# A change to a kernel

A Trainium2 kernel in Tile for eight cores. Each change is traced through the code before it is run; then its result is given, and at the end why.

## The inputs

From the reference program:

~~~python
kernel_name = 'mk_seq_preln_d1_jaxref_r8_008e20'
~~~

The reference program's inputs, by name, type and shape, before any split over the cores:

~~~text
L0_attn_x: bfloat16 [32, 256, 128]
L0_attn_W_in: bfloat16 [512, 128]
L0_attn_conv_w: bfloat16 [256, 1, 4]
L0_attn_conv_b: bfloat16 [256]
L0_attn_W_gate: bfloat16 [96, 256]
L0_attn_W_delta: bfloat16 [256, 64]
L0_attn_delta_bias: bfloat16 [256]
L0_attn_A_log: bfloat16 [256, 16]
L0_attn_D: bfloat16 [256]
L0_attn_W_out: bfloat16 [128, 256]
L0_ffn_gate_w: bfloat16 [8, 128]
L0_ffn_w_gate: bfloat16 [8, 128, 176]
L0_ffn_w_up: bfloat16 [8, 128, 176]
L0_ffn_w_down: bfloat16 [8, 176, 128]
L0_ffn_sw_gate: bfloat16 [128, 352]
L0_ffn_sw_up: bfloat16 [128, 352]
L0_ffn_sw_down: bfloat16 [352, 128]
~~~

## The kernel

This version passes the check below.

~~~python
import numpy as np
import ml_dtypes
import concourse.bass as bass
from concourse import mybir
from concourse.kernels.custom_comms.mesh import tile_mesh_allgather_device
ALU = mybir.AluOpType
AF = mybir.ActivationFunctionType
BF = mybir.dt.bfloat16
F32 = mybir.dt.float32
AX = mybir.AxisListType.X
CORES = ("core_a", "core_b", "hbm")
GROUPS = [list(range(8))]
H2 = 2
NG = 2
S = 16
E = 8
FE = 176
NF = E * FE
NSH = 352
def input_shard_spec():
    return {"L0_attn_x": (CORES, None, None)}
def kernel(tc, ins, outs):
    nc = tc.nc
    out = outs[0][:, :, :]
    V, G, A, PE, SP = nc.vector, nc.gpsimd, nc.scalar, nc.tensor, nc.sync
    I = {k[3:]: v[(slice(None),) * len(v.shape)] for k, v in ins.items()}
    x_d = I["attn_x"]
    cst = np.zeros((128, 192), np.float32)
    cst[:, :128] = np.eye(128)
    cst[:, 128:] = np.tile(np.eye(64), (2, 1))
    cst_d = nc.inline_tensor(cst.astype(ml_dtypes.bfloat16), name="cst")
    with (
        tc.tile_pool(name="w", bufs=1) as wp,
        tc.tile_pool(name="act", bufs=1) as ap,
        tc.tile_pool(name="rot", bufs=2) as rp,
        tc.tile_pool(name="dr", bufs=1, space=bass.MemoryType.DRAM) as dp,
        tc.tile_pool(name="psx", bufs=2, space=bass.MemoryType.PSUM) as px,
        tc.tile_pool(name="psm", bufs=3, space=bass.MemoryType.PSUM) as pm,
        tc.tile_pool(name="psy", bufs=1, space=bass.MemoryType.PSUM) as py,
    ):
        def mm_bank(name, dt=F32, cols=512):
            return pm.tile([128, cols], dt, name=name, tag="mm")
        xt = [wp.tile([128, 4, 128], BF, name=f"x{g}") for g in range(NG)]
        xgd = x_d.rearrange("n (t b) d -> (n t) (b d)", b=4)
        cs = wp.tile([128, 192], BF, name="cs")
        ident = cs[:, :128]
        win = wp.tile([128, 4, 128], BF, name="win")
        cw = wp.tile([128, 2, 4], BF, name="cw")
        wg_ = wp.tile([96, 256], BF, name="wgate")
        wd_ = wp.tile([128, 2, 64], BF, name="wdelta")
        cols = wp.tile([128, 3, 2], BF, name="cols")
        alog = wp.tile([128, 2, S], BF, name="alog")
        wo_ = wp.tile([128, 256], BF, name="wout")
        gw_ = wp.tile([8, 128], BF, name="gw")
        SP.dma_start(out=xt[0][:].rearrange("p b d -> p (b d)"), in_=xgd[:128])
        A.dma_start(out=cs[:], in_=cst_d[:, :])
        SP.dma_start(out=win[:], in_=I["attn_W_in"].rearrange("(a p) d -> p a d", p=128))
        A.dma_start(out=cw[:], in_=I["attn_conv_w"].rearrange("(a p) o k -> p a (o k)", p=128))
        SP.dma_start(out=alog[:], in_=I["attn_A_log"].rearrange("(a p) s -> p a s", p=128))
        SP.dma_start(out=xt[1][:].rearrange("p b d -> p (b d)"), in_=xgd[128:])
        SP.dma_start(out=wg_[:], in_=I["attn_W_gate"])
        SP.dma_start(out=wd_[:], in_=I["attn_W_delta"].rearrange("(a p) r -> p a r", p=128))
        SP.dma_start(out=gw_[:], in_=I["ffn_gate_w"])
        SP.dma_start(out=wo_[:], in_=I["attn_W_out"])
        for i, nm_ in enumerate(("attn_conv_b", "attn_delta_bias", "attn_D")):
            G.dma_start(out=cols[:, i], in_=I[nm_].rearrange("(a p) -> p a", p=128))
        xr = wp.tile([128, 4, 2, 128], BF, name="xr")
        wg = wp.tile([128, 14 * 128], BF, name="wg")
        wu = wp.tile([128, 14 * 128], BF, name="wu")
        wdn = wp.tile([128, 14, 128], BF, name="wdn")
        def load_late():
            SP.dma_start(out=xr[:].rearrange("p n c d -> p n (c d)"), in_=x_d.rearrange("n (t c) d -> t n (c d)", c=2))
            SP.dma_start(out=wu[:, :NF].rearrange("d (e f) -> d e f", e=E),
                         in_=I["ffn_w_up"].rearrange("e d f -> d e f"))
            SP.dma_start(out=wu[:, NF:NF + NSH], in_=I["ffn_sw_up"])
            for j in range(11):
                for e, z in segs[j]:
                    if z is not None:
                        lo = max(128 * j, e * FE)
                        hi = min(128 * j + 128, (e + 1) * FE)
                        SP.dma_start(out=wuz[:, z, lo - 128 * j:hi - 128 * j],
                                     in_=I["ffn_w_up"][e, :, lo - e * FE:hi - e * FE])
            SP.dma_start(out=wg[:, :NF].rearrange("d (e f) -> d e f", e=E),
                         in_=I["ffn_w_gate"].rearrange("e d f -> d e f"))
            SP.dma_start(out=wg[:, NF:NF + NSH], in_=I["ffn_sw_gate"])
            SP.dma_start(out=wdn[:, :11, :], in_=I["ffn_w_down"].rearrange("e f d -> (e f) d")
                         .rearrange("(j p) d -> p j d", p=128))
            SP.dma_start(out=wdn[:, 11:13, :], in_=I["ffn_sw_down"][:256].rearrange("(j p) d -> p j d", p=128))
            SP.dma_start(out=wdn[:96, 13, :], in_=I["ffn_sw_down"][256:])
        xnT = [ap.tile([128, 2, 259], BF, name=f"xnT{g}") for g in range(NG)]
        u = [ap.tile([128, 2, 2, 256], BF, name=f"u{g}") for g in range(NG)]
        so = [ap.tile([128, 2, 2, 256], BF, name=f"so{g}") for g in range(NG)]
        dl = [ap.tile([128, 2, 2, 256], BF, name=f"dl{g}") for g in range(NG)]
        du = [ap.tile([128, 2, 2, 256], BF, name=f"du{g}") for g in range(NG)]
        duT = [ap.tile([128, 4, 2, 128], BF, name=f"duT{g}") for g in range(NG)]
        dgb = [ap.tile([128, 4, S, 64], BF, name=f"dgb{g}") for g in range(NG)]
        cbc = [ap.tile([128, 2, S, 256], BF, name=f"cbc{g}") for g in range(NG)]
        yg = [ap.tile([128, 2, 256], BF, name=f"yg{n}") for n in range(4)]
        NFB = 20
        fb = [ap.tile([128, 2, 2, 256], BF, name=f"fb{i}") for i in range(NFB)]
        bT = [ap.tile([128, 4, S], BF, name=f"bT{g}") for g in range(NG)]
        npow = wp.tile([128, 4], F32, name="npow")
        colf = wp.tile([128, 3, 2], F32, name="colf")
        wint = wp.tile([128, 4, 256], BF, name="wint")
        wot = wp.tile([128, 2, 128], BF, name="wot")
        wbc = wp.tile([128, 2, 32], BF, name="wbc")
        wz = wp.tile([128, 2, 256], BF, name="wz")
        nega = wp.tile([128, 2, S], F32, name="nega")
        ddiag = wp.tile([128, 2, 128], BF, name="ddiag")
        def ln_stats(src, nb):
            st = rp.tile([128, nb, 6], F32, name="st")
            mv = rp.tile([128, nb, 2], F32, name="mv")
            for b in range(nb):
                V.bn_stats(out=st[:, b, :], in_=src[:, b, :])
            for b in range(nb):
                V.bn_aggr(out=mv[:, b, :], in_=st[:, b, :])
            ve = rp.tile([128, nb], F32, name="ve")
            V.tensor_scalar(out=ve[:], in0=mv[:, :, 1], scalar1=1e-5, scalar2=None, op0=ALU.add)
            rs = rp.tile([128, nb], F32, name="rs")
            G.tensor_tensor(out=rs[:], in0=ve[:], in1=npow[:, :nb], op=ALU.pow)
            return mv, rs
        def normalise(dst, src, mv, rs, nb, eng):
            if eng is A:
                nm = rp.tile([128, nb], F32, name="nm")
                V.scalar_tensor_tensor(out=nm[:], in0=mv[:, :, 0], scalar=-1.0, in1=rs[:], op0=ALU.mult, op1=ALU.mult)
            for b in range(nb):
                if eng is A:
                    A.activation(dst[:, b, :], src[:, b, :], AF.Identity, scale=rs[:, b:b + 1], bias=nm[:, b:b + 1])
                else:
                    V.tensor_scalar(out=dst[:, b, :], in0=src[:, b, :], scalar1=mv[:, b, 0:1], scalar2=rs[:, b:b + 1],
                                    op0=ALU.subtract, op1=ALU.mult)
        wout = wp.tile([128, 2, 128], BF, name="woutT")
        gwc = wp.tile([128, 2, 8], BF, name="gwc")
        wog = wp.tile([128, 2, 2, 8], BF, name="wog")
        xrT = wp.tile([128, 4, 2, 128], BF, name="xrT")
        segs = []
        nsplit = 0
        for j in range(11):
            e0 = (128 * j) // FE
            e1 = (128 * j + 127) // FE
            if e0 == e1:
                segs.append([(e0, None)])
            else:
                segs.append([(e0, nsplit), (e1, nsplit + 1)])
                nsplit += 2
        wuz = wp.tile([128, nsplit, 128], BF, name="wuz")
        gh = wp.tile([8, 2, 128], BF, name="gh")
        def prep_router_rows():
            gs = wp.tile([8, 1], F32, name="gs")
            V.tensor_reduce(out=gs[:], in_=gw_[:], axis=AX, op=ALU.add)
            V.tensor_scalar(out=gs[:], in0=gs[:], scalar1=1.0 / 128, scalar2=None, op0=ALU.mult)
            gf = wp.tile([8, 128], F32, name="gf")
            V.tensor_scalar(out=gf[:], in0=gw_[:], scalar1=gs[:], scalar2=None, op0=ALU.subtract)
            V.tensor_copy(out=gh[:, 0, :], in_=gf[:])
            V.tensor_tensor(out=gh[:, 1, :], in0=gf[:], in1=gh[:, 0, :], op=ALU.subtract)
        def prep_router_T():
            pt = bank("pd", "pt1", BF)
            for i in range(2):
                PE.transpose(pt[:, 256 + 8 * i:264 + 8 * i], gh[:, i, :], ident[:8, :8])
            for a in range(2):
                PE.transpose(pt[:, a * 128:(a + 1) * 128], wo_[:, a * 128:(a + 1) * 128], ident)
            return pt
        def prep_router_evac(pt):
            V.tensor_copy(out=gwc[:], in_=pt[:, 256:272].rearrange("p (i e) -> p i e", i=2))
            V.tensor_copy(out=wout[:], in_=pt[:, :256].rearrange("p (a h) -> p a h", a=2))
        def prep_router():
            prep_router_rows()
            yield
            ptr = prep_router_T()
            yield
            prep_router_evac(ptr)
        def prep_late():
            pw = mm_bank("pw")
            for a in range(2):
                for i in range(2):
                    PE.matmul(pw[:, a * 8:a * 8 + 8], wo_[:, a * 128:(a + 1) * 128], gwc[:, i, :], start=(i == 0), stop=(i == 1))
            yield
            for a in range(2):
                V.tensor_copy(out=wog[:, a, 0, :], in_=pw[:, a * 8:a * 8 + 8])
            for a in range(2):
                V.tensor_tensor(out=wog[:, a, 1, :], in0=pw[:, a * 8:a * 8 + 8], in1=wog[:, a, 0, :], op=ALU.subtract)
            for n in range(4):
                px_ = mm_bank("pxr", BF, 1024)
                for c in range(2):
                    PE.transpose(px_[:, c * 128:(c + 1) * 128], xr[:, n, c, :], ident)
                A.copy(xrT[:, n].rearrange("p c t -> p (c t)"), px_[:, :256])
                yield
        def spread_b(eng, g, s0, s1, bs=range(4)):
            n = s1 - s0
            for b in bs:
                eng.tensor_tensor(out=dgb[g][:, b, s0:s1],
                                  in0=cs[:, 128:].unsqueeze(1).broadcast_to([128, n, 64]),
                                  in1=bT[g][:, b, s0:s1].unsqueeze(2).broadcast_to([128, n, 64]), op=ALU.mult)
        def quarter(t, b):
            return t.rearrange("p q (t b) -> p b (q t)", b=4)[:, b, :]
        zero = wp.tile([128, 512], BF, name="zero")
        def bank(tag, name, dt=F32):
            pool, bufs = {"mm": (pm, 3), "x": (px, 2), "y": (py, 2), "pd": (py, 1)}[tag]
            return pool.tile([128, 512 if dt is F32 else 1024], dt, name=name, tag=tag, bufs=bufs)
        def input_stage():
            V.memset(zero[:], 0.0)
            V.memset(npow[:], -0.5)
            wps = bank("pd", "warm")
            def warm(n):
                for _ in range(n):
                    PE.matmul(wps[:], zero[:, :128], zero[:], start=True, stop=True)
            warm(9)
            G.memset(xnT[0][:, :, 0:3], 0.0)
            G.memset(xnT[1][:, :, 0:3], 0.0)
            for i in range(8):
                G.memset(fb[i][:, :, :, 0:1], 0.0)
            G.memset(wg[:, NF + NSH:], 0.0)
            G.memset(wu[:, NF + NSH:], 0.0)
            G.memset(wdn[96:, 13, :], 0.0)
            A.activation(nega[:], alog[:], AF.Exp)
            dmy = rp.tile([128, 1], F32, name="dmy")
            A.activation(dmy[:], zero[:, 0:1], AF.Silu)
            cwf = rp.tile([128, 2, 4], F32, name="cwf")
            dg = []
            for a in range(2):
                d_ = rp.tile([128, 4, 128], BF, name="dgk")
                dg.append(d_)
            def wint_diag(a):
                for k in range(4):
                    V.tensor_scalar(out=dg[a][:, k, :], in0=ident, scalar1=cwf[:, a, k:k + 1], scalar2=None, op0=ALU.mult)
            def wint_mm(a):
                ps = bank("mm", "ps_wint")
                PE.matmul(ps[:], win[:, a, :], dg[a][:].rearrange("p k h -> p (k h)"), start=True, stop=True)
                return ps[:].rearrange("p (k h) -> p k h", k=4)
            tp = bank("y", "tpx", BF)
            def to_hidden(g, xn):
                o = tp[:, 512 * g:512 * g + 512]
                for b in range(4):
                    PE.transpose(o[:, b * 128:(b + 1) * 128], xn[:, b, :], ident)
                (A.copy if g == 0 else V.tensor_copy)(xnT[g][:, :, 3:].rearrange("p q (t b) -> p q b t", b=4),
                                                      o.rearrange("p (b q t) -> p q b t", b=4, q=2))
            mv0, rs0 = ln_stats(xt[0], 4)
            V.tensor_copy(out=cwf[:], in_=cw[:])
            wint_diag(0)
            G.tensor_copy(out=colf[:], in_=cols[:])
            G.tensor_scalar(out=nega[:], in0=nega[:], scalar1=-1.0, scalar2=0.0, op0=ALU.mult, op1=ALU.add)
            pt2 = bank("y", "pt2", BF)
            for a in range(2):
                PE.transpose(pt2[:, 512 + a * 128:512 + (a + 1) * 128], win[:, 2 + a, :], ident)
            pw0 = wint_mm(0)
            A.copy(wint[:, :, 0:128], pw0)
            warm(2)
            xn0 = rp.tile([128, 4, 128], BF, name="xn", bufs=1)
            normalise(xn0, xt[0], mv0, rs0, 4, V)
            to_hidden(0, xn0)
            wint_diag(1)
            pw1 = wint_mm(1)
            A.copy(wint[:, :, 128:256], pw1)
            for a in range(2):
                PE.transpose(pt2[:64, a * 128:(a + 1) * 128], wd_[:, a, :], ident)
            for a in range(2):
                PE.transpose(pt2[:, 256 + a * 96:256 + a * 96 + 96], wg_[:, a * 128:(a + 1) * 128], ident[:96, :96])
            wdt = wp.tile([64, 256], BF, name="wdt")
            A.copy(wdt[:], pt2[:64, :256])
            mv1, rs1 = ln_stats(xt[1], 4)
            G.memset(wuz[:], 0.0)
            for i in range(8, NFB):
                G.memset(fb[i][:, :, :, 0:1], 0.0)
            conv(0, 0, "x")
            conv_act(0, 0)
            V.tensor_copy(out=wot[:], in_=pt2[:, 512:768].rearrange("p (a h) -> p a h", a=2))
            V.tensor_copy(out=wbc[:], in_=pt2[:, 256:448].rearrange("p (a h) -> p a h", a=2)[:, :, 64:96])
            psd = bank("mm", "psd")
            for a in range(2):
                PE.matmul(psd[:, a * 256:(a + 1) * 256], wg_[:64, a * 128:(a + 1) * 128], wdt[:], start=True, stop=True)
            V.tensor_copy(out=wz[:], in_=psd[:].rearrange("p (a h) -> p a h", a=2))
            conv(0, 1, "x")
            conv_act(0, 1)
            xn1 = rp.tile([128, 4, 128], BF, name="xn", bufs=1)
            normalise(xn1, xt[1], mv1, rs1, 4, V)
            to_hidden(1, xn1)
            warm(2)
            for a in range(2):
                V.tensor_scalar(out=ddiag[:, a, :], in0=ident, scalar1=colf[:, 2, a:a + 1], scalar2=None, op0=ALU.mult)
            delta(0, "x")
            pb, pc = bc_mm(0)
            conv(1, 0, "mm")
            conv(1, 1, "mm")
            bc_evac(0, pb, pc)
            spread_b(V, 0, 0, 2)
            spread_b(G, 0, 4, 8)
            softplus(0)
            delta_u(0, 0)
            spread_b(V, 0, 2, 4)
            transpose_du(0, 0, "pd")
            spread_b(G, 0, 8, 10)
            load_late()
        pus = {}
        def conv(g, a, tag):
            pu = bank(tag, "pu")
            for k in range(4):
                PE.matmul(pu[:], wint[:, k, a * 128:(a + 1) * 128], xnT[g][:, :, k:k + 256],
                          start=(k == 0), stop=(k == 3))
            pus[g, a] = pu
        def conv_act(g, a):
            A.activation(u[g][:, a].rearrange("p q t -> p (q t)"), pus.pop((g, a))[:], AF.Silu, bias=colf[:, 0, a:a + 1])
        pzs = {}
        def delta(g, tag, ms=(0, 1)):
            for m in ms:
                pz = bank(tag, "pz")
                for a in range(2):
                    PE.matmul(pz[:], wz[:, a, m * 128:(m + 1) * 128], u[g][:, a].rearrange("p q t -> p (q t)"),
                              start=(a == 0), stop=(a == 1))
                pzs[g, m] = pz
        def delta_u(g, m):
            V.tensor_tensor(out=du[g][:, m], in0=dl[g][:, m], in1=u[g][:, m], op=ALU.mult)
        def softplus(g, ms=(0, 1)):
            for m in ms:
                A.activation(dl[g][:, m].rearrange("p q t -> p (q t)"), pzs[g, m][:], AF.Softplus, bias=colf[:, 1, m:m + 1])
        def bc_mm(g):
            pc = bank("mm", "pc")
            for a in range(2):
                PE.matmul(pc[:S, :], wbc[:, a, 16:32], u[g][:, a].rearrange("p q t -> p (q t)"), start=(a == 0), stop=(a == 1))
            pb = bank("mm", "pb")
            for b in range(4):
                for a in range(2):
                    PE.matmul(pb[:, b * S:(b + 1) * S], quarter(u[g][:, a], b), wbc[:, a, :16],
                              start=(a == 0), stop=(a == 1))
            return pb, pc
        def bc_evac(g, pb, pc):
            csb = rp.tile([S, 2, 256], BF, name="csb")
            V.tensor_copy(out=csb[:], in_=pc[:S, :].rearrange("p (q t) -> p q t", q=2))
            V.tensor_copy(out=bT[g][:], in_=pb[:, :64].rearrange("p (b s) -> p b s", b=4))
            cdr = dp.tile([2, S, 256], BF, name=f"cdr{g}")
            SP.dma_start(out=cdr[:, :, :].rearrange("q s t -> s q t"), in_=csb[:])
            for i in range(4):
                for q in range(2):
                    SP.dma_start(out=cbc[g][:, q, 4 * i:4 * i + 4],
                                 in_=cdr[q, 4 * i:4 * i + 4].unsqueeze(0).broadcast_to([128, 4, 256]))
        def outgate(g, tags=("mm", "mm")):
            for a in range(2):
                po = bank(tags[a], "po")
                PE.matmul(po[:], wot[:, a, :], xnT[g][:, :, 3:], start=True, stop=True)
                A.activation(so[g][:, a].rearrange("p q t -> p (q t)"), po[:], AF.Silu)
        def transpose_du(g, a, tag):
            td = bank(tag, "td", BF)
            for b in range(4):
                PE.transpose(td[:, b * 128:(b + 1) * 128], quarter(du[g][:, a], b), ident)
            V.tensor_copy(out=duT[g][:, :, a, :], in_=td[:, :512].rearrange("p (b h) -> p b h", b=4))
        def first_group():
            yield
            delta_u(0, 1)
            yield
            transpose_du(0, 1, "pd")
            yield
            for s0 in (10, 12, 14):
                spread_b(G, 0, s0, s0 + 2)
                yield
                yield
            yield from prep_router()
        def second_group():
            conv_act(1, 0)
            conv_act(1, 1)
            outgate(0, ("mm", "pd"))
            yield
            yield
            yield
            pb, pc = bc_mm(1)
            yield
            bc_evac(1, pb, pc)
            outgate(1)
            yield
            for m in range(2):
                delta(1, "mm", (m,))
                yield
            softplus(1)
            hold[0] = False
            todo = [(V, s0, b0) for s0 in (0, 2) for b0 in (0, 2)] + [(G, s0, b0) for s0 in range(4, 16, 2) for b0 in (0, 2)]
            def piece(i):
                e, s0, b0 = todo[i]
                spread_b(e, 1, s0, s0 + 2, (b0, b0 + 1))
            for i in (4, 5, 6):
                piece(i)
                yield
            for m in range(2):
                delta_u(1, m)
            piece(7)
            yield
            for a in range(2):
                transpose_du(1, a, "mm")
                piece(8 + a)
                yield
            late = prep_late()
            for i in (0, 1, 2, 3, 10, 11, 12, 13, 14, 15):
                piece(i)
                next(late, None)
                yield
            for _ in late:
                yield
        hold = [False]
        fs = {}
        def exps(g):
            for a in range(2):
                for sp in range(8):
                    i = a * 8 + sp
                    f = fb[(16 * g + i) % NFB]
                    for s in range(2):
                        A.activation(f[:, :, s, 1:], dl[g][:, a, :, 1:], AF.Exp,
                                     scale=nega[:, a, 2 * sp + s:2 * sp + s + 1])
                        fs[g, a, sp] = f
                        yield
        chunks = [(n, a, sp) for a in range(2) for sp in range(8) for n in range(2)]
        chunks += [(n, a, sp) for n in (2, 3) for a in range(2) for sp in range(8)]
        K = len(chunks)
        xbs, chs, yps = {}, {}, {}
        def emit_x(k):
            n, a, sp = chunks[k]
            g, q = divmod(n, 2)
            xb = px.tile([128, 2, 256], F32, name="xb", tag="x")
            for b in range(4):
                PE.matmul(xb[:].rearrange("p s (t b) -> p s b t", b=4)[:, :, b, :], duT[g][64 * q:64 * q + 64, b, a, :],
                          dgb[g][64 * q:64 * q + 64, b, 2 * sp:2 * sp + 2, :], start=True, stop=True)
            xbs[k] = xb
        def emit_scan(k):
            n, a, sp = chunks[k]
            g, q = divmod(n, 2)
            hs = rp.tile([128, 2, 256], BF, name="hs", bufs=5)
            V.tensor_tensor_scan(out=hs[:].rearrange("p s t -> p (s t)"),
                                 data0=fs[g, a, sp][:, q].rearrange("p s t -> p (s t)"),
                                 data1=xbs.pop(k)[:].rearrange("p s t -> p (s t)"),
                                 initial=0.0, op0=ALU.mult, op1=ALU.add)
            ch = rp.tile([128, 2, 256], BF, name="ch", bufs=5)
            (V if k >= K - 2 or (k < 32 and k % 5 == 2) else G).tensor_tensor(out=ch[:], in0=hs[:], in1=cbc[g][:, q, 2 * sp:2 * sp + 2], op=ALU.mult)
            chs[k] = ch
        def emit_y(k):
            n, a, sp = chunks[k]
            g, q = divmod(n, 2)
            if sp == 0:
                yps[n, a] = py.tile([128, 256], F32, name="yp", tag="y", bufs=2)
                PE.matmul(yps[n, a][:], ddiag[:, a, :], u[g][:, a, q, :], start=True, stop=False)
            ch = chs.pop(k)
            for s in range(2):
                PE.matmul(yps[n, a][:], ident, ch[:, s, :], start=False, stop=(sp == 7 and s == 1))
        def emit_yg(k):
            n, a, sp = chunks[k]
            if sp == 7:
                g, q = divmod(n, 2)
                V.tensor_tensor(out=yg[n][:, a], in0=yps.pop((n, a))[:], in1=so[g][:, a, q], op=ALU.mult)
        def stage_c(n, fast):
            ygc = yg[n][:].rearrange("p a (t c) -> p a c t", c=2)
            def project(dst, close, part=(0, 1, 2)):
                for i in part:
                    for c in range(2):
                        if i == 0:
                            PE.matmul(dst[:, c, :], ident, xr[:, n, c, :], start=(c == 0), stop=False)
                        else:
                            PE.matmul(dst[:, c, :], ygc[:, i - 1, c, :], wout[:, i - 1, :], start=False,
                                      stop=(close and c == 1 and i == 2))
            def logits(dst, part=(0, 1, 2)):
                for k in part:
                    for c in range(2):
                        for i in range(2):
                            lhs, rhs = (xrT[:, n, c, :], gwc[:, i, :]) if k == 0 else (ygc[:, k - 1, c, :], wog[:, k - 1, i, :])
                            PE.matmul(dst[:, c * 8:c * 8 + 8], lhs, rhs, start=(k == 0 and c == 0 and i == 0),
                                      stop=(k == 2 and c == 1 and i == 1))
            pp = mm_bank("p1")
            p1 = pp[:, :256].rearrange("p (b d) -> p b d", b=2)
            pl = mm_bank("pl")[:, :16]
            if fast:
                project(p1, True, (0, 1))
                logits(pl, (0, 1))
                yield
                project(p1, True, (2,))
                logits(pl, (2,))
            else:
                project(p1, True)
                logits(pl)
            plv = pl.rearrange("p (b e) -> p b e", b=2)
            if fast:
                x1, lr = p1, plv
            else:
                x1 = rp.tile([128, 2, 128], F32, name="x1")
                lr = rp.tile([128, 2, 8], F32, name="lr")
                A.copy(x1[:], p1)
                A.copy(lr[:], plv)
                yield
            yield
            mv, rs = ln_stats(x1, 2)
            mx = rp.tile([128, 2, 8], F32, name="mx")
            for b in range(2):
                V.max(out=mx[:, b, :], in_=lr[:, b, :])
            mk = rp.tile([128, 2, 8], F32, name="mk")
            V.tensor_tensor(out=mk[:], in0=lr[:], in1=mx[:, :, 1:2].broadcast_to([128, 2, 8]), op=ALU.is_ge)
            yield
            if n < 2:
                yield
            ls = rp.tile([128, 2, 8], F32, name="ls")
            for b in range(2):
                V.tensor_scalar(out=ls[:, b, :], in0=lr[:, b, :], scalar1=mx[:, b, 0:1], scalar2=rs[:, b:b + 1],
                                op0=ALU.subtract, op1=ALU.mult)
            th = rp.tile([128, 2, 8], F32, name="th")
            A.activation(th[:], ls[:], AF.Tanh, scale=0.5)
            xn = rp.tile([128, 2, 128], BF, name="xn2")
            normalise(xn, x1, mv, rs, 2, V if fast else A)
            yield
            tp = mm_bank("tp2", BF, 1024)
            for b in range(2):
                PE.transpose(tp[:, b * 128:(b + 1) * 128], xn[:, b, :], ident)
            xT = rp.tile([128, 256], BF, name="xT")
            if not fast:
                A.copy(xT[:], tp[:, :256])
            om = rp.tile([128, 2, 8], F32, name="om")
            V.tensor_scalar(out=om[:], in0=th[:], scalar1=-1.0, scalar2=1.0, op0=ALU.mult, op1=ALU.add)
            V.reciprocal(out=om[:], in_=om[:])
            if fast:
                V.tensor_copy(out=xT[:], in_=tp[:, :256])
            ee = rp.tile([128, 2, 2, 8], F32, name="ee")
            V.scalar_tensor_tensor(out=ee[:, 1], in0=om[:], scalar=-0.5, in1=mk[:], op0=ALU.add, op1=ALU.mult)
            V.tensor_scalar(out=ee[:, 0], in0=om[:], scalar1=-0.5, scalar2=None, op0=ALU.add)
            if not fast:
                yield
            zz = rp.tile([128, 2, 2], F32, name="zz")
            V.tensor_reduce(out=zz[:], in_=ee[:], axis=AX, op=ALU.add)
            den = rp.tile([128, 2], F32, name="den")
            V.scalar_tensor_tensor(out=den[:], in0=zz[:, 0, :], scalar=1e-20, in1=zz[:, 1, :], op0=ALU.mult, op1=ALU.add)
            rd = rp.tile([128, 2], F32, name="rd")
            V.reciprocal(out=rd[:], in_=den[:])
            cm = rp.tile([128, 2, 8], BF, name="cm")
            V.scalar_tensor_tensor(out=cm[:], in0=ee[:, 1], scalar=2.5, in1=rd[:].unsqueeze(2).broadcast_to([128, 2, 8]),
                                   op0=ALU.mult, op1=ALU.mult)
            yield
            sgs, ups = {}, {}
            xc = rp.tile([128, 8, 256], BF, name="xc", bufs=2)
            hT = rp.tile([128, 14, 256], BF, name="hT")
            pds = []
            def start_down():
                pds.append(bank("pd", "pd")[:, :256].rearrange("p (c d) -> p c d", c=2))
                project(pds[0], False)
            def gate(jp):
                pg = mm_bank("pg")
                for i in range(2):
                    j = 2 * jp + i
                    PE.matmul(pg[:, i * 256:(i + 1) * 256], wg[:, j * 128:(j + 1) * 128], xT[:], start=True, stop=True)
                sg = rp.tile([128, 512], BF, name="sg", bufs=7)
                A.activation(sg[:], pg[:], AF.Silu)
                sgs[jp] = sg
            def up(jp, evac, tag="mm"):
                pu = bank(tag, "pup")
                for i in range(2):
                    j = 2 * jp + i
                    o = pu[:, i * 256:(i + 1) * 256]
                    if j >= 11:
                        PE.matmul(o, wu[:, j * 128:(j + 1) * 128], xT[:], start=True, stop=True)
                    else:
                        for z_, (e, z) in enumerate(segs[j]):
                            w = wu[:, j * 128:(j + 1) * 128] if z is None else wuz[:, z, :]
                            PE.matmul(o, w, xc[:, e, :], start=(z_ == 0), stop=(z_ == len(segs[j]) - 1))
                if evac:
                    us = rp.tile([128, 512], BF, name="us", bufs=3)
                    A.copy(us[:], pu[:])
                    pu = us
                ups[jp] = pu
            def glu(jp):
                V.tensor_tensor(out=hT[:, 2 * jp:2 * jp + 2, :].rearrange("p j t -> p (j t)"), in0=sgs.pop(jp)[:], in1=ups.pop(jp)[:], op=ALU.mult)
            def down(c, jps):
                for jp in jps:
                    for j in (2 * jp, 2 * jp + 1):
                        PE.matmul(pds[0][:, c, :], hT[:, j, c * 128:(c + 1) * 128], wdn[:, j, :], start=False,
                                  stop=(j == 11 and c == 1))
            if fast:
                gate(6)
                gate(0)
                up(6, False, "x")
                start_down()
                glu(6)
                def comb(e, tag):
                    pcb = bank(tag, "pcb")
                    for i in range(2):
                        for c in range(2):
                            PE.matmul(pcb[:, (2 * i + c) * 128:(2 * i + c + 1) * 128],
                                      cm[:, c, e + i:e + i + 1].broadcast_to([128, 128]), ident, start=True, stop=True)
                    V.tensor_tensor(out=xc[:, e:e + 2, :], in0=xT[:].unsqueeze(1).broadcast_to([128, 2, 256]),
                                    in1=pcb[:].rearrange("p (e t) -> p e t", e=2), op=ALU.mult)
                def down2(jp):
                    for c in range(2):
                        down(c, (jp,))
                comb(0, "x")
                comb(2, "y")
                gate(1)
                up(0, False, "x")
                glu(0)
                comb(4, "y")
                gate(2)
                up(1, False, "y")
                glu(1)
                comb(6, "x")
                gate(3)
                up(2, False, "y")
                glu(2)
                gate(4)
                down2(6)
                up(3, True, "x")
                gate(5)
                up(4, False, "x")
                up(5, True, "y")
                glu(4)
                glu(3)
                glu(5)
                for jp in (0, 1, 2, 4, 3, 5):
                    down2(jp)
            else:
                tcm = mm_bank("tcm", BF, 1024)
                for c in range(2):
                    PE.transpose(tcm[:8, c * 128:(c + 1) * 128], cm[:, c, :], ident)
                cmT = rp.tile([8, 256], BF, name="cmT")
                A.copy(cmT[:], tcm[:8, :256])
                cmd = dp.tile([8, 256], BF, name=f"cmd{n}")
                SP.dma_start(out=cmd[:], in_=cmT[:])
                cmb = rp.tile([128, 8, 256], BF, name="cmb", bufs=1)
                SP.dma_start(out=cmb[:], in_=cmd[:, :].unsqueeze(0).broadcast_to([128, 8, 256]))
                gate(6)
                gate(0)
                yield
                up(6, True)
                gate(1)
                gate(2)
                yield
                glu(6)
                gate(3)
                yield
                gate(4)
                gate(5)
                for e in (3, 4, 5, 6, 7):
                    G.tensor_tensor(out=xc[:, e:e + 1], in0=xT[:].unsqueeze(1), in1=cmb[:, e:e + 1], op=ALU.mult)
                for e0, e1 in ((0, 3),):
                    V.tensor_tensor(out=xc[:, e0:e1], in0=xT[:].unsqueeze(1).broadcast_to([128, e1 - e0, 256]),
                                    in1=cmb[:, e0:e1], op=ALU.mult)
                yield
                up(0, True)
                up(1, True)
                yield
                for jp in (2, 4):
                    up(jp, True)
                    up(jp + 1, True)
                    glu(jp - 2)
                    glu(jp - 1)
                    yield
                start_down()
                glu(4)
                glu(5)
                for c in range(2):
                    down(c, (6, 0))
                yield
                for c in range(2):
                    down(c, (1, 2, 3))
                yield
                for c in range(2):
                    down(c, (4, 5))
            res = rp.tile([128, 2, 128], BF, name="res")
            A.copy(res[:], pds[0])
            every = rp.tile([128, 8, 256], BF, name="every", bufs=1)
            tile_mesh_allgather_device(tc, every[:], res[:].rearrange("p c d -> p (c d)"), "R p f -> S p R f",
                                       replica_groups=GROUPS)
            SP.dma_start(out=out.rearrange("(r n) (t c) d -> n t r (c d)", n=4, c=2)[n], in_=every[:])
        def run(gen):
            for _ in gen:
                pass
        ET = mybir.EngineType
        with tc.manual_schedule(engines={ET.DVE, ET.Activation, ET.PE, ET.Pool}):
            input_stage()
            ex0, ex1 = exps(0), exps(1)
            def step(gen, n):
                for _ in range(n):
                    next(gen, None)
            step(ex0, 4)
            emit_x(0)
            BURST = 6
            side = []
            starts = {0: [first_group()], BURST: [second_group()], 34: [stage_c(0, False)], 38: [stage_c(1, False)], 51: [stage_c(2, False)]}
            LAG = 3
            for k in range(K):
                if k + 1 < K:
                    emit_x(k + 1)
                if k == BURST:
                    hold[0] = True
                if not hold[0]:
                    for _ in range(2):
                        if next(ex0, True) is True:
                            next(ex1, None)
                if k < K:
                    emit_scan(k)
                if k >= LAG:
                    emit_y(k - LAG)
                if k >= LAG + 1:
                    emit_yg(k - LAG - 1)
                side += starts.get(k, [])
                for gen in list(side):
                    try:
                        next(gen)
                    except StopIteration:
                        side.remove(gen)
            last = stage_c(3, True)
            for k in range(K - LAG, K):
                if k == K - 1:
                    next(last)
                emit_y(k)
            emit_yg(K - 1)
            while next(last, True) is None:
                for gen in side:
                    next(gen, None)
            for gen in side:
                run(gen)
~~~

## The check

Each version is built for the chip and then run in the instruction-level simulator with its race detector on. The run must end, and the outputs must be finite and agree with the reference within bounds. A version can fail by a data race, a semaphore race, a deadlock, NaN or inf, wrong values, a read of memory that it has not written, or a refusal by the build. The simulator fills memory that was never written with NaN and refuses most reads of bytes that still belong to an earlier tile. Tile gives a tile its slot at its first write; tiles of one tag take their slots in the order in which the code first writes them, while other ready work may be reordered; a deadlock over slots is found when the kernel is built.

## Change 1, to the kernel above

~~~diff
--- before.py
+++ after.py
@@ -279,15 +279,14 @@
                 V.tensor_scalar(out=ddiag[:, a, :], in0=ident, scalar1=colf[:, 2, a:a + 1], scalar2=None, op0=ALU.mult)
             delta(0, "x")
             pb, pc = bc_mm(0)
+            softplus(0)
+            delta_u(0, 0)
+            transpose_du(0, 0, "pd", evac=False)
             conv(1, 0, "mm")
-            conv(1, 1, "mm")
             bc_evac(0, pb, pc)
             spread_b(V, 0, 0, 2)
+            transpose_evac(0, 0)
             spread_b(G, 0, 4, 8)
-            softplus(0)
-            delta_u(0, 0)
-            spread_b(V, 0, 2, 4)
-            transpose_du(0, 0, "pd")
             spread_b(G, 0, 8, 10)
             load_late()
         pus = {}
@@ -337,12 +336,20 @@
                 po = bank(tags[a], "po")
                 PE.matmul(po[:], wot[:, a, :], xnT[g][:, :, 3:], start=True, stop=True)
                 A.activation(so[g][:, a].rearrange("p q t -> p (q t)"), po[:], AF.Silu)
-        def transpose_du(g, a, tag):
+        tds = {}
+        def transpose_du(g, a, tag, evac=True):
             td = bank(tag, "td", BF)
             for b in range(4):
                 PE.transpose(td[:, b * 128:(b + 1) * 128], quarter(du[g][:, a], b), ident)
+            tds[g, a] = td
+            if evac:
+                transpose_evac(g, a)
+        def transpose_evac(g, a):
+            td = tds.pop((g, a))
             V.tensor_copy(out=duT[g][:, :, a, :], in_=td[:, :512].rearrange("p (b h) -> p b h", b=4))
         def first_group():
+            conv(1, 1, "mm")
+            spread_b(V, 0, 2, 4)
             yield
             delta_u(0, 1)
             yield
@@ -363,13 +370,12 @@
             pb, pc = bc_mm(1)
             yield
             bc_evac(1, pb, pc)
-            outgate(1)
-            yield
-            for m in range(2):
-                delta(1, "mm", (m,))
-                yield
+            delta(1, "mm", (0,))
+            yield
+            delta(1, "mm", (1,))
             softplus(1)
             hold[0] = False
+            yield
             todo = [(V, s0, b0) for s0 in (0, 2) for b0 in (0, 2)] + [(G, s0, b0) for s0 in range(4, 16, 2) for b0 in (0, 2)]
             def piece(i):
                 e, s0, b0 = todo[i]
@@ -489,6 +495,8 @@
             yield
             if n < 2:
                 yield
+            if n == 0:
+                outgate(1)
             ls = rp.tile([128, 2, 8], F32, name="ls")
             for b in range(2):
                 V.tensor_scalar(out=ls[:, b, :], in0=lr[:, b, :], scalar1=mx[:, b, 0:1], scalar2=rs[:, b:b + 1],
@@ -623,6 +631,7 @@
                 glu(6)
                 gate(3)
                 yield
+                yield
                 gate(4)
                 gate(5)
                 for e in (3, 4, 5, 6, 7):
~~~

### Trace

1. The hunks in order.
 - Input stage: `softplus(0)`, `delta_u(0, 0)` and the transposes move ahead of `conv(1, 0, "mm")`. `conv(1, 1, "mm")` and `spread_b(V, 0, 2, 4)` leave. Tags: mm (3 slots), x (2), pd (1).
 - `transpose_du` gains `evac`, with dict `tds` and `transpose_evac`.
 - `first_group` takes the conv and the spread before its first yield.
 - `second_group`: `outgate(1)` leaves, and both `delta(1, ...)` calls, `softplus(1)` and `hold[0] = False` come earlier.
 - `stage_c`: `outgate(1)` for n == 0 (two mm tiles, `so[1]`).
 - `stage_c`, not fast: one more `yield` between `gate(3)` and `gate(4)`. This shifts tags sg (7), us (3), xc, hT, pd and mm against the other generators.

2. Input stage, mm slots. The first writes run ps_wint, ps_wint, psd, pc, pb, pu(1,0). The last takes a slot freed no later than the `wz` copy of psd, which is already issued. `bc_evac` then frees pc and pb. The pz pair in x is read by `softplus(0)`, issued before `emit_x(0)`. On pd, the warm tile has no reader, and `td` follows its last matmul. `tds[0, 0]` is filled before `transpose_evac(0, 0)` pops it. The dict exists before `input_stage()` runs. This closes.

3. Is dgb[0] columns 2:4 written before it is read? `emit_x(0)` and `emit_x(1)` use sp 0, columns 0:2. Column pair 2:4 is first read by `emit_x(2)`, issued at k=1. `first_group` runs `spread_b(V, 0, 2, 4)` at k=0. The write comes first in the code, so Tile has a RAW dependency to enforce.

4. pus[1,1] is now written at k=0 and consumed by `conv_act(1, 1)` at k=6. Between them no other mm tile is requested; `transpose_du(0, 1, "pd")` uses pd. Closed by the `BURST: [second_group()]` start.

5. `second_group` from k=6: bc_mm at k=9; bc_evac and delta m=0 at k=10; delta m=1, softplus and hold off at k=11. The two pz tiles take slots freed by the k=6 Silu and the k=10 copies. Exps resume at k=12, when 8 tiles are done. Chunk 16 needs the ninth, produced at k=12. Tile 20+m overwrites fb[m] at about k=24+m, after its last scan at 2m+1 for every m up to 11 (35 against 23). `exps(1)` starts at k=20, after softplus(1). No fault here.

6. Is `so[1]` written in time? `stage_c(0, False)` starts at k=34. Its trips are: t0 project and copies, t1 empty, t2 stats, t3 the `n < 2` yield, t4 outgate. So outgate is at k=38. The first reader is `emit_yg(39)` at k=43. Both po tiles are emptied at once by Silu on the same trip. That move holds.

7. The extra yield. The trips of a non-fast `stage_c` with n < 2 now read: t4 normalise; t5 transposes; t6 cm; t7 `gate(6)`, `gate(0)`; t8 `up(6, True)`, `gate(1)`, `gate(2)`; t9 `glu(6)`, `gate(3)`; t10 empty; t11 `gate(4)`, `gate(5)`, xc; t12 `up(0, True)`, `up(1, True)`; t13 up(2), up(3), `glu(0)`, `glu(1)`. Core 0's n plays no part; n=0 starts at k=34 and n=1 at k=38. Correction to the wording just used: the core number plays no part; n=0 and n=1 are two generators on every core. When n=0 is at t, n=1 is at t-4.

8. Tag sg has `bufs=7`. Allocations by n=0: jp 6, 0 at k=41; 1, 2 at k=42; 3 at k=43; 4, 5 at k=45. That fills seven slots. `glu(6)` at k=43 frees one, so after k=45's own gates six are live: jp 0 to 5. In the same k=45, n=1 is at t7. Its `gate(6)` takes the freed slot. Its `gate(0)` is the ninth sg tile and needs a second release.

9. Who gives that release? Only n=0's `glu(0)` or a later glu can, on V, first at t13, k=47. `glu(0)` reads `ups.pop(0)`, which is the `us` tile written by `A.copy(us[:], pu[:])` inside `up(0, True)`, at t12, k=46. That copy sits on the Activation engine after n=1's `A.activation(sg[:], pg[:], AF.Silu)` of k=45. The run is under `tc.manual_schedule(engines={ET.DVE, ET.Activation, ET.PE, ET.Pool})`, whose name and engine list point to code order on Activation. Thus the Silu waits for a slot freed by glu(0) on V, glu(0) waits for the copy, and the copy waits behind the Silu: a cycle.

10. Did the earlier version have the same cycle? There t10 held gates 4 and 5 (k=44) and t11 held `up(0, True)` and `up(1, True)` (k=45). In the side list n=0 is stepped before n=1, so both copies preceded n=1's `gate(0)` Silu on Activation. `glu(0)` at k=46 on V had its inputs already issued, and nothing ahead of it on V needed that Silu: `emit_scan(46)` uses `emit_x(46)`, issued at the top of k=45. The single extra trip moves the copy from before the Silu to after it.

11. Could another release help? The x1, th, cm and xc tags play no role in sg. Jp 1 to 5 of n=0 need `up` copies later still. All seven live sg tiles, jp 0 to 5 of n=0 and jp 6 of n=1, depend on Activation copies that are issued after k=45, so the choice of slot does not matter. Only a reordering of Activation could avoid it, and the `manual_schedule` line speaks against that.

12. Remaining: the `stage_c(2)` start at k=51 and the pd and every tiles of `stage_c` come after the cycle and cannot be met first. No new operand shape or memory type is introduced by the moves; the transposes and copies keep their engines.

13. Weighing: the moves in the input stage, `first_group`, `second_group` and outgate hold by program order. The extra yield makes a slot cycle on sg that does not depend on timing, only on code order. The forecast is a deadlock over slots, found when the kernel is built. The remaining doubt is whether the builder keeps Activation strictly in code order.

Verdict before the run: it deadlocks (chance of passing: 7 in 100).

### Result

The version deadlocked.

~~~text
concourse.bass_interp.DeadlockException: Deadlock detected!
Tile sg_1382 (needed by I-1383, InstActivation from kernel.py::548) is waiting for a slot of tag 'sg' (without tag= or offset=, a tile's tag is its name) of pool 'rot' (bufs=7); all of that tag's slots are held by sg_1248, sg_1269, sg_1274, sg_1304, sg_1350, sg_1355, sg_1377.
Tile pup_1407 (needed by I-1408, InstMatmult from kernel.py::556) is waiting for a slot of tag 'mm' of pool 'psm' (bufs=3); all of that tag's slots are held by pg_1379, pup_1395, pup_1401.
If the tiles on a line above must be live at the same time, raise bufs= for their tag or give some of them another tag.
Core 0, ins I-1400, InstTensorCopy from kernel.py::563 deadlocked waiting for instruction I-1383, InstActivation from kernel.py::548 to start in instruction I-1400
Core 0, ins I-1406, InstTensorCopy from kernel.py::563 deadlocked waiting for instruction I-1400, InstTensorCopy from kernel.py::563 to start in instruction I-1406
Core 0, ins I-1409, InstMatmult from kernel.py::556 deadlocked waiting for instruction I-1408, InstMatmult from kernel.py::556 to start in instruction I-1409
Core 0, ins I-1411, InstTensorCopy from kernel.py::563 deadlocked waiting for instruction I-1408, InstMatmult from kernel.py::556 to complete in instruction I-1411
Core 0, ins I-1411, InstTensorCopy from kernel.py::563 deadlocked waiting for instruction I-1409, InstMatmult from kernel.py::556 to complete in instruction I-1411
Core 0, ins I-1411, InstTensorCopy from kernel.py::563 deadlocked waiting for instruction I-1406, InstTensorCopy from kernel.py::563 to start in instruction I-1411
Core 0, ins I-1413, InstMatmult from kernel.py::546 deadlocked waiting for instruction I-1408, InstMatmult from kernel.py::556 to start in instruction I-1413
Core 0, ins I-1413, InstMatmult from kernel.py::546 deadlocked waiting for instruction I-1409, InstMatmult from kernel.py::556 to start in instruction I-1413
[cut]
~~~

## Trying a fix

Steps 8 and 9 found this fault: `sg_1382` is `gate(0)` of n=1, its Silu I-1383 blocks the copies behind it, and seven sg tiles hold `bufs=7`. A repair must issue the `up(0, True)` copy before that Silu; starting n=1 one trip later keeps the added yield.

~~~diff
--- before.py
+++ after.py
@@ -681,5 +681,5 @@
             BURST = 6
             side = []
-            starts = {0: [first_group()], BURST: [second_group()], 34: [stage_c(0, False)], 38: [stage_c(1, False)], 51: [stage_c(2, False)]}
+            starts = {0: [first_group()], BURST: [second_group()], 34: [stage_c(0, False)], 39: [stage_c(1, False)], 51: [stage_c(2, False)]}
             LAG = 3
             for k in range(K):
~~~

At k=46 the generator n=0 now issues both `up` copies before n=1 reaches `gate(0)`; `glu(0)` at k=47 frees the slot. No space is added. The generator n=1 ends at k=56, before the first gates of n=2 at k=57. The tail is tight: n=2 ends in the fourth round of the closing loop, just before the last generator takes pd. A hidden fault in the other moves is the remaining risk. Chance of passing: 87 in 100.

The patched version passed the check.

The run confirms that restoring the order of copy and Silu cures the fault; the patched version was not run on a chip. "A repair must issue" is too strong: by the count of live tiles alone, `bufs=8` for `sg` would also serve if SBUF had the space for it, untested here. All of change 1 stays; the patch gives up one trip of overlap between n=0 and n=1. The moved hunks passed together, none alone.

## Why change 1 failed

The rule is that, on an engine kept in code order, at least one slot of the tag must have a release that does not depend on an instruction queued behind the one that waits for the slot. It comes from Tile's slots and from an Activation queue kept in code order. Before the change, the offset of four trips protected these lines: n=0's copies in `up(0, True)` and `up(1, True)` were issued ahead of n=1's first gates. The added trip used up that margin, and an offset of five restores it.

On a chip. The build stops while the instructions are being ordered, so no program exists and nothing reaches a chip.

The trace in hindsight. The forecast was right. Step 9 decided it, on step 8's count, and both hold. Steps 9 and 11 inferred Activation's code order from the name `manual_schedule`; the message settles that doubt, since the copy waits for the Silu "to start". Step 10's reason that the earlier order was safe holds on recount, and the patched version returns n=0's copies and n=1's first gates to that relative order, one trip later. Its pass bears out step 13, which found no fault in the other moves.

To carry over. When a yield is added to a generator that is interleaved with a copy of itself on engines kept in code order, recount the live tiles of each shared tag per trip. Then check that whatever frees the next slot does not need an instruction queued behind the one waiting for it.
